# Second matmul of the expert FFN moved to split float32r operands, with double-buffered output weights and per-expert loops on ScalarE and VectorE

A Trainium2 kernel in raw Bass, reviewed for correctness before it was run.

## The reference

~~~python
import numpy as np
import jax
import jax.numpy as jnp
def _softmax(x, axis=-1):
    return jax.nn.softmax(x, axis=axis)
def _gelu(x):
    return jax.nn.gelu(x, approximate=True)
def _silu(x):
    return jax.nn.silu(x)
def _sigmoid(x):
    return jax.nn.sigmoid(x)
def _layernorm(x, axis=-1, eps=1e-05):
    m = jnp.mean(x, axis=axis, keepdims=True)
    v = jnp.var(x, axis=axis, keepdims=True)
    return (x - m) / jnp.sqrt(v + eps)
def _scatter_add(tgt, idx, src, axis=0):
    return tgt.at[idx].add(src)
def _segment_sum(src, seg, n):
    return jax.ops.segment_sum(src, seg, n)
kernel_name = 'mk_cond_seq_d1_seqx_r4_e78fef'
def setup_inputs(seed: int=0):
    np.random.seed(seed)
    _w = jnp.asarray
    def _rec_inputs():
        import jax
        import jax.numpy as jnp
        _rk = jax.random.key(seed)
        x = -0.0002928 + 1 * jax.random.normal(jax.random.fold_in(_rk, 1), (32, 64, 256), jnp.float32)
        _lenS = 64 - jax.random.randint(jax.random.fold_in(_rk, 7), (32,), 0, max(1, 64 // 4) + 1, jnp.int32)
        _lenS2 = 64 - jax.random.randint(jax.random.fold_in(_rk, 8), (32,), 0, max(1, 64 // 4) + 1, jnp.int32)
        itok_B_0_7 = jax.random.randint(jax.random.fold_in(_rk, 11), (32,), 0, 8, jnp.int32)
        return (x, itok_B_0_7)
    x, itok_B_0_7 = _rec_inputs()
    def _L0_cond_setup():
        import jax, jax.numpy as jnp
        import numpy as np
        E, H, I = (8, 256, 1024)
        B, S = (4, 256)
        LN_EPS = 1e-12
        key = jax.random.key(seed)
        ks = jax.random.split(key, 8)
        x = jax.random.normal(ks[0], (B, S, H), dtype=jnp.float32)
        expert_idx = jax.random.randint(ks[1], (B,), 0, E, dtype=jnp.int64)
        Wi = jax.random.normal(ks[2], (E, H, I), dtype=jnp.float32) * 0.02
        bi = jnp.zeros((E, I), dtype=jnp.float32)
        Wo = jax.random.normal(ks[3], (E, I, H), dtype=jnp.float32) * 0.02
        bo = jnp.zeros((E, H), dtype=jnp.float32)
        gamma = jnp.ones((E, H), dtype=jnp.float32)
        beta = jnp.zeros((E, H), dtype=jnp.float32)
        return {'input_tensor': x, 'expert_idx': expert_idx, 'Wi': Wi, 'bi': bi, 'Wo': Wo, 'bo': bo, 'gamma': gamma, 'beta': beta}
    _L0_cond_all = _L0_cond_setup()
    _L0_cond_in = {k: v for k, v in _L0_cond_all.items() if k in ('Wi', 'bi', 'Wo', 'bo', 'gamma', 'beta')}
    del _L0_cond_all
    return {'x': x, 'itok_B_0_7': itok_B_0_7, 'L0_cond_Wi': _L0_cond_in['Wi'], 'L0_cond_bi': _L0_cond_in['bi'], 'L0_cond_Wo': _L0_cond_in['Wo'], 'L0_cond_bo': _L0_cond_in['bo'], 'L0_cond_gamma': _L0_cond_in['gamma'], 'L0_cond_beta': _L0_cond_in['beta']}
def reference(x, itok_B_0_7, L0_cond_Wi, L0_cond_bi, L0_cond_Wo, L0_cond_bo, L0_cond_gamma, L0_cond_beta):
    import jax
    import jax.numpy as jnp
    def _L0_cond_ref(input_tensor, expert_idx, Wi, bi, Wo, bo, gamma, beta):
        import jax, jax.numpy as jnp
        import numpy as np
        E, H, I = (8, 256, 1024)
        B, S = (4, 256)
        LN_EPS = 1e-12
        Wi_b = Wi[expert_idx]
        bi_b = bi[expert_idx]
        Wo_b = Wo[expert_idx]
        bo_b = bo[expert_idx]
        g_b = gamma[expert_idx]
        be_b = beta[expert_idx]
        h = jax.nn.gelu(jnp.einsum('bsh,bhi->bsi', input_tensor, Wi_b) + bi_b[:, None, :], approximate=False)
        o = jnp.einsum('bsi,bih->bsh', h, Wo_b) + bo_b[:, None, :]
        r = o + input_tensor
        mu = jnp.mean(r, axis=-1, keepdims=True)
        var = jnp.mean(jnp.square(r - mu), axis=-1, keepdims=True)
        y = (r - mu) * jax.lax.rsqrt(var + LN_EPS)
        return y * g_b[:, None, :] + be_b[:, None, :]
    x = _L0_cond_ref(x, itok_B_0_7, L0_cond_Wi, L0_cond_bi, L0_cond_Wo, L0_cond_bo, L0_cond_gamma, L0_cond_beta)
    return x
_drawn_inputs = setup_inputs
def setup_inputs(seed=0):
    import zlib
    import numpy as np
    out = dict(_drawn_inputs(seed))
    spreads = {'L0_cond_bi': (0.0, 0.1),
     'L0_cond_bo': (0.0, 0.1),
     'L0_cond_gamma': (1.0, 0.2),
     'L0_cond_beta': (0.0, 0.1)}
    factors = {}
    for name, (base, spread) in spreads.items():
        noise = np.random.default_rng([zlib.crc32(name.encode()), seed]).standard_normal(out[name].shape)
        drawn = base * np.exp(spread * noise) if base else spread * noise
        out[name] = jnp.asarray(drawn.astype(out[name].dtype))
    for name, factor in factors.items():
        out[name] = (out[name] * factor).astype(out[name].dtype)
    return out
~~~

## The kernel before

This version passed the check below.

~~~python
from contextlib import ExitStack
import concourse.bass as bass
from concourse import mybir
FP32 = mybir.dt.float32
I32 = mybir.dt.int32
ALU = mybir.AluOpType
ACT = mybir.ActivationFunctionType
P = 128
LN_EPS = 1e-12
def expert_ffn(nc, x, idx, Wi, bi, Wo, bo, gamma, beta, out):
    B, S, H = x.shape
    E, _, I = Wi.shape
    PAIR = P // S
    HC, IC = H // P, I // P
    MAX_BLOCKS = (B + E) // PAIR
    TILES = MAX_BLOCKS + 2
    SLOTS_X = TILES * PAIR
    LN_STEPS = 4
    assert PAIR == 2
    T_SRC, T_VALID, T_EXPERT, T_BEGIN, T_END = 0, SLOTS_X, 2 * SLOTS_X, 3 * SLOTS_X, 3 * SLOTS_X + E
    T_ALL = 3 * SLOTS_X + 2 * E
    ctx = ExitStack()
    with ctx:
        def sb(name, shape, dt=FP32):
            return ctx.enter_context(nc.sbuf_tensor(name, shape, dt))
        def pb(name, shape, dt=FP32):
            return ctx.enter_context(nc.psum_tensor(name, shape, dt))
        def sem(name):
            return ctx.enter_context(nc.semaphore(name))
        wi = sb("wi", [P, E, HC, I])
        wo = sb("wo", [P, E, IC, H])
        x_in = sb("x_in", [P, 2, H])
        xs = sb("xs", [P, TILES + 1, H])
        xT = sb("xT", [P, 2, HC, P])
        h = sb("h", [P, IC, P])
        biT = sb("biT", [P, E * IC])
        bi_rows = sb("bi_rows", [E * IC, P])
        bo_bc = sb("bo_bc", [P, E, H])
        gamma_bc = sb("gamma_bc", [P, E, H])
        beta_bc = sb("beta_bc", [P, E, H])
        ident = sb("ident", [P, P])
        r = sb("r", [P, H])
        centred = sb("centred", [P, H])
        stats = sb("stats", [P, 6])
        meanvar = sb("meanvar", [P, 2])
        var_eps = sb("var_eps", [P, 1])
        minus_half = sb("minus_half", [P, 1])
        rstd = sb("rstd", [P, 1])
        scratch = sb("scratch", [P, 1])
        idx_i = sb("idx_i", [B, 1], I32)
        idx_f = sb("idx_f", [B, 1])
        expert_iota = sb("expert_iota", [B, E])
        slot_iota = sb("slot_iota", [B, SLOTS_X])
        sample_iota = sb("sample_iota", [B, 1])
        before = sb("before", [B, B])
        ones = sb("ones", [B, B])
        onehot = sb("onehot", [B, E])
        pairs_i = sb("pairs_i", [B, E], I32)
        halved_i = sb("halved_i", [B, E], I32)
        nblocks = sb("nblocks", [B, E])
        ends = sb("ends", [B, 2 * E])
        place = sb("place", [B, E])
        placed = sb("placed", [B, E])
        slot_of = sb("slot_of", [B, 1])
        perm = sb("perm", [B, SLOTS_X])
        table = sb("table", [1, T_ALL], I32)
        preact = pb("preact", [P, IC // 2, 512])
        sums = pb("sums", [P, 512])[:, 0:H]
        xT_ps = pb("xT_ps", [P, 512])
        tab_ps = pb("tab_ps", [P, 512])
        def xs_row(n):
            return xs[:, bass.ds(n, 1), :].rearrange("p o h -> p (o h)")
        def preact_chunk(c):
            return preact[:, c // 2, (c % 2) * P:(c % 2 + 1) * P]
        idx_loaded = sem("idx_loaded")
        bi_loaded = sem("bi_loaded")
        bo_loaded = sem("bo_loaded")
        rows_loaded = sem("rows_loaded")
        wi_loaded = [sem(f"wi_loaded{e}") for e in range(E)]
        wo_loaded = [sem(f"wo_loaded{e}") for e in range(E)]
        x_loaded = sem("x_loaded")
        x_loaded_1 = sem("x_loaded_1")
        const_step = sem("const_step")
        sort_step = sem("sort_step")
        ranked = sem("ranked")
        permuted = sem("permuted")
        table_ready = sem("table_ready")
        biT_ps_ready = sem("biT_ps_ready")
        biT_ready = sem("biT_ready")
        xT_ps_ready = sem("xT_ps_ready")
        xT_ready = sem("xT_ready")
        preact_ready = sem("preact_ready")
        gelu_done = sem("gelu_done")
        h_used = sem("h_used")
        x_biased = sem("x_biased")
        sums_free = sem("sums_free")
        ln_step = sem("ln_step")
        var_ready = sem("var_ready")
        rstd_ready = sem("rstd_ready")
        y_ready = sem("y_ready")
        stored = sem("stored")
        block = ctx.enter_context(nc.Block())
        def load_wi(eng, e):
            eng.dma_start(wi[:, e, :, :], Wi[e, :, :].rearrange("(k p) n -> p k n", p=P)).then_inc(wi_loaded[e], 16)
        def load_wo(eng, e):
            eng.dma_start(wo[:, e, :, :], Wo[e, :, :].rearrange("(c p) n -> p c n", p=P)).then_inc(wo_loaded[e], 16)
        def load_rows(eng, dst, src, done):
            eng.dma_start(dst[:, :, :].rearrange("p e h -> p (e h)"),
                          src.rearrange("e h -> (e h)").partition_broadcast(P)).then_inc(done, 16)
        def in_buffer(t):
            return int(isinstance(t, int) and t == 1)
        def entry(eng, at, hi, lo=0):
            return eng.value_load(table[0:1, bass.ds(at, 1)], min_val=lo, max_val=hi)
        def all_blocks(eng):
            return entry(eng, T_END + E - 1, MAX_BLOCKS, B // PAIR)
        @block.sync
        def _(sp):
            sp.dma_start(idx_i[:, :], idx.rearrange("(b o) -> b o", o=1)).then_inc(idx_loaded, 16)
            sp.dma_start(bi_rows[:, :], bi.rearrange("e (c p) -> (e c) p", p=P)).then_inc(bi_loaded, 16)
            sp.wait_ge(table_ready, 1)
            def load_block(t):
                b0 = entry(sp, PAIR * t, B - 1)
                b1 = entry(sp, PAIR * t + 1, B - 1)
                if not isinstance(t, int):
                    sp.wait_ge(x_biased, t)
                elif t > 1:
                    sp.wait_ge(x_biased, 1 if t == 2 else t)
                for half, b in enumerate((b0, b1)):
                    sp.dma_start(x_in[half * S:(half + 1) * S, in_buffer(t), :],
                                 x[bass.ds(b, 1), :, :].rearrange("o s h -> (o s) h")).then_inc(x_loaded_1 if in_buffer(t) else x_loaded, 16)
            load_block(0)
            load_block(1)
            load_wo(sp, 0)
            load_block(2)
            load_rows(sp, gamma_bc, gamma, rows_loaded)
            load_block(3)
            load_rows(sp, beta_bc, beta, rows_loaded)
            for e in range(E):
                if e + 1 < E:
                    load_wi(sp, e + 1)
                    load_wo(sp, e + 1)
                begin = entry(sp, T_BEGIN + e, MAX_BLOCKS)
                first = sp.snap(begin + (begin < 1) + (begin < 2))
                end = entry(sp, T_END + e, MAX_BLOCKS)
                with sp.If(first < end):
                    with sp.Fori(first + 2, end + 2) as t:
                        load_block(t)
                    sp.nop()
                with sp.Else():
                    sp.nop()
        @block.gpsimd
        def _(pool):
            nc.gpsimd.iota(expert_iota[:, :], [[1, E]], base=0, channel_multiplier=0,
                           allow_small_or_imprecise_dtypes=True).then_inc(const_step, 1)
            nc.gpsimd.iota(slot_iota[:, :], [[1, SLOTS_X]], base=0, channel_multiplier=0,
                           allow_small_or_imprecise_dtypes=True).then_inc(const_step, 1)
            nc.gpsimd.iota(sample_iota[:, :], [[0, 1]], base=0, channel_multiplier=1,
                           allow_small_or_imprecise_dtypes=True).then_inc(const_step, 1)
            nc.gpsimd.memset(ones[:, :], 1.0).then_inc(const_step, 1)
            nc.gpsimd.memset(ident[:, :], 0.0).then_inc(const_step, 1)
            nc.gpsimd.memset(minus_half[:, :], -0.5).then_inc(const_step, 1)
            pool.wait_ge(const_step, 6)
            nc.gpsimd.affine_select(out=before[:, :], in_=ones[:, :], compare_op=ALU.is_gt, fill=0.0, base=0,
                                    pattern=[[1, B]], channel_multiplier=-1).then_inc(const_step, 1)
            nc.gpsimd.affine_select(out=ident[:, :], in_=ident[:, :], compare_op=ALU.not_equal, fill=1.0, base=0,
                                    pattern=[[-1, P]], channel_multiplier=1).then_inc(const_step, 1)
            pool.wait_ge(table_ready, 1)
            blocks = all_blocks(pool)
            with pool.Fori(0, blocks) as j:
                pool.wait_ge(var_ready, j + 1)
                nc.gpsimd.tensor_tensor(rstd[:, :], var_eps[:, :], minus_half[:, :], ALU.pow).then_inc(rstd_ready, 1)
                pool.wait_ge(y_ready, j + 1)
                b0 = entry(pool, j * PAIR, B - 1)
                pool.dma_start(out[bass.ds(b0, 1), :, :].rearrange("o s h -> (o s) h"),
                               xs_row(j + 1)[0:S, :]).then_inc(stored, 16)
                b1 = entry(pool, j * PAIR + 1, B - 1)
                valid = entry(pool, j * PAIR + (T_VALID + 1), 1)
                with pool.If(valid > 0):
                    pool.dma_start(out[bass.ds(b1, 1), :, :].rearrange("o s h -> (o s) h"),
                                   xs_row(j + 1)[S:P, :]).then_inc(stored, 16)
                with pool.Else():
                    pool.nop()
            pool.wait_ge(stored, 16 * B)
        @block.scalar
        def _(act):
            load_wi(act, 0)
            load_rows(act, bo_bc, bo, bo_loaded)
            act.sem_inc(gelu_done, IC)
            act.sem_inc(h_used, IC)
            act.wait_ge(const_step, 8)
            nc.scalar.activation(scratch[:, :], minus_half[:, :], ACT.Gelu)
            act.wait_ge(table_ready, 1)
            act.wait_ge(biT_ready, 1)
            blocks = all_blocks(act)
            with act.Fori(0, blocks) as j:
                e = entry(act, j * PAIR + T_EXPERT, E - 1)
                for c in range(IC):
                    if c % 2 == 0:
                        act.wait_ge(preact_ready, j * IC + (c + 2))
                    act.wait_ge(h_used, j * IC + (c + 1))
                    nc.scalar.activation(h[:, c, :], preact_chunk(c), ACT.Gelu,
                                         bias=biT[:, bass.ds(e * IC + c, 1)]).then_inc(gelu_done, 1)
        @block.vector
        def _(dve):
            steps = [0]
            def chain(ins):
                steps[0] += 1
                ins.then_inc(sort_step, 1)
                dve.wait_ge(sort_step, steps[0])
            dve.wait_ge(idx_loaded, 16)
            dve.wait_ge(const_step, 8)
            chain(nc.vector.tensor_copy(idx_f[:, :], idx_i[:, :]))
            chain(nc.vector.tensor_scalar(onehot[:, :], expert_iota[:, :], idx_f[:, 0:1], None, ALU.is_equal))
            dve.wait_ge(ranked, 1)
            chain(nc.vector.tensor_scalar(pairs_i[:, :], tab_ps[0:B, E:2 * E], float(PAIR - 1), None, ALU.add))
            chain(nc.vector.tensor_scalar(halved_i[:, :], pairs_i[:, :], 1, None, ALU.logical_shift_right))
            chain(nc.vector.tensor_copy(nblocks[:, :], halved_i[:, :]))
            chain(nc.vector.tensor_tensor_scan(ends[:, E:2 * E], ones[:, 0:E], nblocks[:, :], 0.0, ALU.mult, ALU.add))
            chain(nc.vector.tensor_tensor(ends[:, 0:E], ends[:, E:2 * E], nblocks[:, :], ALU.subtract))
            chain(nc.vector.scalar_tensor_tensor(place[:, :], ends[:, 0:E], float(PAIR), tab_ps[0:B, 0:E],
                                                 ALU.mult, ALU.add))
            chain(nc.vector.tensor_tensor(placed[:, :], place[:, :], onehot[:, :], ALU.mult))
            chain(nc.vector.reduce_sum(slot_of[:, :], placed[:, :], mybir.AxisListType.X))
            chain(nc.vector.tensor_scalar(perm[:, :], slot_iota[:, :], slot_of[:, 0:1], None, ALU.is_equal))
            dve.wait_ge(permuted, 1)
            chain(nc.vector.tensor_copy(table[0:1, T_BEGIN:T_ALL], ends[0:1, :]))
            nc.vector.tensor_copy(table[0:1, 0:T_BEGIN], tab_ps[0:1, 2 * E:2 * E + 3 * SLOTS_X]).then_inc(table_ready, 1)
            dve.wait_ge(table_ready, 1)
            dve.wait_ge(biT_ps_ready, 1)
            nc.vector.tensor_copy(biT[:, :], tab_ps[:, 256:256 + E * IC]).then_inc(biT_ready, 1)
            def take_xT(t):
                dve.wait_ge(xT_ps_ready, t + 1)
                nc.vector.tensor_copy(xT[:, bass.ds(t % 2, 1), :, :].rearrange("p o k n -> p (o k n)"),
                                      xT_ps[:, 0:H]).then_inc(xT_ready, 1)
                e = entry(dve, t * PAIR + T_EXPERT, E - 1)
                nc.vector.tensor_tensor(xs_row(t + 1), x_in[:, in_buffer(t), :], bo_bc[:, bass.ds(e, 1), :].rearrange("p o h -> p (o h)"),
                                        ALU.add).then_inc(x_biased, 1)
            def layer_norm(n):
                e = entry(dve, n * PAIR + (T_EXPERT - PAIR), E - 1)
                dve.wait_ge(x_biased, n)
                dve.wait_ge(h_used, n * IC + IC)
                row = xs_row(n)
                nc.vector.tensor_tensor(r[:, :], sums, row, ALU.add).then_inc(sums_free, 1)
                dve.wait_ge(sums_free, n + 1)
                nc.vector.bn_stats(stats[:, :], r[:, :]).then_inc(ln_step, 1)
                dve.wait_ge(ln_step, n * LN_STEPS + 1)
                dve.sem_inc(ln_step, 1)
                nc.vector.bn_aggr(meanvar[:, :], stats[:, :]).then_inc(ln_step, 1)
                dve.wait_ge(ln_step, n * LN_STEPS + 3)
                dve.wait_ge(rows_loaded, 16 * 2)
                nc.vector.tensor_scalar(var_eps[:, :], meanvar[:, 1:2], LN_EPS, None, ALU.add).then_inc(var_ready, 1)
                nc.vector.scalar_tensor_tensor(centred[:, :], r[:, :], meanvar[:, 0:1],
                                               gamma_bc[:, bass.ds(e, 1), :].rearrange("p o h -> p (o h)"),
                                               ALU.subtract, ALU.mult).then_inc(ln_step, 1)
                dve.wait_ge(ln_step, n * LN_STEPS + 4)
                dve.wait_ge(rstd_ready, n)
                nc.vector.scalar_tensor_tensor(row, centred[:, :], rstd[:, 0:1],
                                               beta_bc[:, bass.ds(e, 1), :].rearrange("p o h -> p (o h)"),
                                               ALU.mult, ALU.add).then_inc(y_ready, 1)
            dve.sem_inc(sums_free, 1)
            dve.sem_inc(ln_step, LN_STEPS)
            dve.wait_ge(bo_loaded, 16)
            blocks = all_blocks(dve)
            take_xT(0)
            take_xT(1)
            with dve.Fori(0, blocks) as j:
                take_xT(j + 2)
                with dve.If(j > 0):
                    layer_norm(j)
                with dve.Else():
                    dve.nop()
            layer_norm(blocks)
        @block.tensor
        def _(pe):
            pe.wait_ge(const_step, 8)
            pe.wait_ge(sort_step, 2)
            nc.tensor.matmul(tab_ps[0:B, 0:E], before[:, :], onehot[:, :], start=True, stop=True)
            nc.tensor.matmul(tab_ps[0:B, E:2 * E], ones[:, :], onehot[:, :], start=True, stop=True).then_inc(ranked, 1)
            pe.wait_ge(sort_step, 11)
            for n, column in enumerate((sample_iota, ones, idx_f)):
                at = 2 * E + n * SLOTS_X
                last = nc.tensor.matmul(tab_ps[0:1, at:at + SLOTS_X], column[:, 0:1], perm[:, :], start=True, stop=True)
            last.then_inc(permuted, 1)
            pe.wait_ge(bi_loaded, 16)
            pe.wait_ge(table_ready, 1)
            nc.tensor.transpose(tab_ps[:, 256:256 + E * IC], bi_rows[:, :],
                                ident[0:E * IC, 0:E * IC]).then_inc(biT_ps_ready, 1)
            def transpose_x(t):
                if isinstance(t, int):
                    pe.wait_ge(x_loaded_1 if t else x_loaded, 16 * PAIR)
                else:
                    pe.wait_ge(x_loaded, t * (16 * PAIR))
                if not isinstance(t, int) or t > 0:
                    pe.wait_ge(xT_ready, t)
                for k in range(HC):
                    last = nc.tensor.transpose(xT_ps[:, k * P:(k + 1) * P],
                                               x_in[:, in_buffer(t), k * P:(k + 1) * P], ident[:, :])
                last.then_inc(xT_ps_ready, 1)
            def first_product(j, e):
                pe.wait_ge(xT_ready, j + 1)
                for c in range(IC):
                    if c % 2 == 0:
                        pe.wait_ge(gelu_done, j * IC + (c + 2))
                    for k in range(HC):
                        last = nc.tensor.matmul(preact_chunk(c), wi[:, e, k, c * P:(c + 1) * P],
                                                xT[:, bass.ds(j % 2, 1), k, :].rearrange("p o n -> p (o n)"),
                                                start=(k == 0), stop=(k == HC - 1))
                    last.then_inc(preact_ready, 1)
            def second_product(n):
                pe.wait_ge(sums_free, n)
                e = entry(pe, n * PAIR + (T_EXPERT - PAIR), E - 1)
                for c in range(IC):
                    pe.wait_ge(gelu_done, n * IC + (c + 1))
                    nc.tensor.matmul(sums, h[:, c, :],
                                     wo[:, bass.ds(e, 1), c, :].rearrange("p o n -> p (o n)"),
                                     start=(c == 0), stop=(c == IC - 1)).then_inc(h_used, 1)
            transpose_x(0)
            transpose_x(1)
            for e in range(E):
                begin = entry(pe, T_BEGIN + e, MAX_BLOCKS)
                end = entry(pe, T_END + e, MAX_BLOCKS)
                with pe.If(begin < end):
                    pe.wait_ge(wi_loaded[e], 16)
                    with pe.Fori(begin, end) as j:
                        first_product(j, e)
                        transpose_x(j + 2)
                        pe.wait_ge(wo_loaded[e], 16)
                        with pe.If(j > 0):
                            second_product(j)
                        with pe.Else():
                            pe.nop()
                    pe.nop()
                with pe.Else():
                    pe.nop()
            second_product(all_blocks(pe))
INPUTS = ["x", "itok_B_0_7", "L0_cond_Wi", "L0_cond_bi", "L0_cond_Wo", "L0_cond_bo", "L0_cond_gamma", "L0_cond_beta"]
def kernel(**inputs):
    import numpy as np
    import concourse.bacc as bacc
    from concourse.bass_utils import run_bass_kernel_spmd
    nc = bacc.Bacc("TRN2", target_bir_lowering=False, num_devices=1)
    arrays, args = {}, []
    for name in INPUTS:
        a = np.ascontiguousarray(inputs[name])
        arrays[name + "_dram"] = a
        args.append(nc.dram_tensor(name + "_dram", a.shape, mybir.dt.from_np(a.dtype), kind="ExternalInput").ap())
    y = nc.dram_tensor("y_dram", inputs["x"].shape, FP32, kind="ExternalOutput").ap()
    expert_ffn(nc, *args, y)
    result = run_bass_kernel_spmd(nc, [arrays], core_ids=[0])
    return result.results[0]["y_dram"]
~~~

## The change

The second product is rebuilt from single-pass float32r matmuls. Each operand is split into a rounded high part and a rounded remainder, and three products (hi·hi, hi·lo, lo·hi) accumulate in PSUM to recover near-fp32 accuracy. ScalarE makes the high parts with Copy activations and VectorE makes the remainders by subtraction, once per expert for `Wo` and in two halves per block for `h`. To pay for the extra buffers, `Wo` is no longer fully resident but streams through two slots. ScalarE and VectorE therefore walk the blocks expert by expert, as TensorE already did.

~~~diff
--- before.py
+++ after.py
@@ -1,8 +1,9 @@
 from contextlib import ExitStack
 import concourse.bass as bass
 from concourse import mybir
 FP32 = mybir.dt.float32
+FP32R = mybir.dt.float32r
 I32 = mybir.dt.int32
 ALU = mybir.AluOpType
 ACT = mybir.ActivationFunctionType
 P = 128
@@ -14,8 +15,9 @@
     HC, IC = H // P, I // P
     MAX_BLOCKS = (B + E) // PAIR
     TILES = MAX_BLOCKS + 2
     SLOTS_X = TILES * PAIR
+    HALF = IC // 2
     LN_STEPS = 4
     assert PAIR == 2
     T_SRC, T_VALID, T_EXPERT, T_BEGIN, T_END = 0, SLOTS_X, 2 * SLOTS_X, 3 * SLOTS_X, 3 * SLOTS_X + E
     T_ALL = 3 * SLOTS_X + 2 * E
@@ -27,13 +29,17 @@
             return ctx.enter_context(nc.psum_tensor(name, shape, dt))
         def sem(name):
             return ctx.enter_context(nc.semaphore(name))
         wi = sb("wi", [P, E, HC, I])
-        wo = sb("wo", [P, E, IC, H])
+        wo_in = sb("wo_in", [P, 2, IC, H])
+        wo_hi = sb("wo_hi", [P, 2, IC, H], FP32R)
+        wo_lo = sb("wo_lo", [P, 2, IC, H], FP32R)
         x_in = sb("x_in", [P, 2, H])
         xs = sb("xs", [P, TILES + 1, H])
         xT = sb("xT", [P, 2, HC, P])
         h = sb("h", [P, IC, P])
+        h_hi = sb("h_hi", [P, IC, P], FP32R)
+        h_lo = sb("h_lo", [P, IC, P], FP32R)
         biT = sb("biT", [P, E * IC])
         bi_rows = sb("bi_rows", [E * IC, P])
         bo_bc = sb("bo_bc", [P, E, H])
         gamma_bc = sb("gamma_bc", [P, E, H])
@@ -76,9 +82,11 @@
         bi_loaded = sem("bi_loaded")
         bo_loaded = sem("bo_loaded")
         rows_loaded = sem("rows_loaded")
         wi_loaded = [sem(f"wi_loaded{e}") for e in range(E)]
-        wo_loaded = [sem(f"wo_loaded{e}") for e in range(E)]
+        wo_loaded = [sem(f"wo_loaded{s}") for s in range(2)]
+        wo_hi_done = sem("wo_hi_done")
+        wo_lo_done = sem("wo_lo_done")
         x_loaded = sem("x_loaded")
         x_loaded_1 = sem("x_loaded_1")
         const_step = sem("const_step")
         sort_step = sem("sort_step")
@@ -90,8 +98,10 @@
         xT_ps_ready = sem("xT_ps_ready")
         xT_ready = sem("xT_ready")
         preact_ready = sem("preact_ready")
         gelu_done = sem("gelu_done")
+        h_hi_done = sem("h_hi_done")
+        h_lo_done = sem("h_lo_done")
         h_used = sem("h_used")
         x_biased = sem("x_biased")
         sums_free = sem("sums_free")
         ln_step = sem("ln_step")
@@ -102,9 +112,11 @@
         block = ctx.enter_context(nc.Block())
         def load_wi(eng, e):
             eng.dma_start(wi[:, e, :, :], Wi[e, :, :].rearrange("(k p) n -> p k n", p=P)).then_inc(wi_loaded[e], 16)
         def load_wo(eng, e):
-            eng.dma_start(wo[:, e, :, :], Wo[e, :, :].rearrange("(c p) n -> p c n", p=P)).then_inc(wo_loaded[e], 16)
+            if e >= 2:
+                eng.wait_ge(wo_lo_done, e - 1)
+            eng.dma_start(wo_in[:, e % 2, :, :], Wo[e, :, :].rearrange("(c p) n -> p c n", p=P)).then_inc(wo_loaded[e % 2], 16)
         def load_rows(eng, dst, src, done):
             eng.dma_start(dst[:, :, :].rearrange("p e h -> p (e h)"),
                           src.rearrange("e h -> (e h)").partition_broadcast(P)).then_inc(done, 16)
         def in_buffer(t):
@@ -186,21 +198,42 @@
             load_wi(act, 0)
             load_rows(act, bo_bc, bo, bo_loaded)
             act.sem_inc(gelu_done, IC)
             act.sem_inc(h_used, IC)
+            act.sem_inc(h_lo_done, 2)
             act.wait_ge(const_step, 8)
             nc.scalar.activation(scratch[:, :], minus_half[:, :], ACT.Gelu)
             act.wait_ge(table_ready, 1)
             act.wait_ge(biT_ready, 1)
-            blocks = all_blocks(act)
-            with act.Fori(0, blocks) as j:
+            def split_wo(e):
+                act.wait_ge(wo_loaded[e % 2], 16 * (e // 2 + 1))
+                if e >= 2:
+                    act.wait_ge(h_used, entry(act, T_END + e - 2, MAX_BLOCKS) * IC + IC)
+                nc.scalar.activation(wo_hi[:, e % 2, :, :], wo_in[:, e % 2, :, :], ACT.Copy).then_inc(wo_hi_done, 1)
+            def gelu_block(j):
                 e = entry(act, j * PAIR + T_EXPERT, E - 1)
                 for c in range(IC):
                     if c % 2 == 0:
                         act.wait_ge(preact_ready, j * IC + (c + 2))
-                    act.wait_ge(h_used, j * IC + (c + 1))
+                    if c % HALF == 0:
+                        act.wait_ge(h_lo_done, j * 2 + (c // HALF + 1))
                     nc.scalar.activation(h[:, c, :], preact_chunk(c), ACT.Gelu,
                                          bias=biT[:, bass.ds(e * IC + c, 1)]).then_inc(gelu_done, 1)
+                for m in range(2):
+                    act.wait_ge(gelu_done, j * IC + (IC + (m + 1) * HALF))
+                    act.wait_ge(h_used, j * IC + (m + 1) * HALF)
+                    nc.scalar.activation(h_hi[:, m * HALF:(m + 1) * HALF, :], h[:, m * HALF:(m + 1) * HALF, :],
+                                         ACT.Copy).then_inc(h_hi_done, 1)
+            for e in range(E):
+                split_wo(e)
+                begin = entry(act, T_BEGIN + e, MAX_BLOCKS)
+                end = entry(act, T_END + e, MAX_BLOCKS)
+                with act.If(begin < end):
+                    with act.Fori(begin, end) as j:
+                        gelu_block(j)
+                    act.nop()
+                with act.Else():
+                    act.nop()
         @block.vector
         def _(dve):
             steps = [0]
             def chain(ins):
@@ -259,18 +292,36 @@
                                                ALU.mult, ALU.add).then_inc(y_ready, 1)
             dve.sem_inc(sums_free, 1)
             dve.sem_inc(ln_step, LN_STEPS)
             dve.wait_ge(bo_loaded, 16)
-            blocks = all_blocks(dve)
+            def split_wo(e):
+                dve.wait_ge(wo_hi_done, e + 1)
+                nc.vector.tensor_tensor(wo_lo[:, e % 2, :, :], wo_in[:, e % 2, :, :],
+                                        wo_hi[:, e % 2, :, :].bitcast(FP32), ALU.subtract).then_inc(wo_lo_done, 1)
+            def split_h(j):
+                for m in range(2):
+                    dve.wait_ge(h_hi_done, j * 2 + (m + 1))
+                    nc.vector.tensor_tensor(h_lo[:, m * HALF:(m + 1) * HALF, :], h[:, m * HALF:(m + 1) * HALF, :],
+                                            h_hi[:, m * HALF:(m + 1) * HALF, :].bitcast(FP32),
+                                            ALU.subtract).then_inc(h_lo_done, 1)
             take_xT(0)
             take_xT(1)
-            with dve.Fori(0, blocks) as j:
-                take_xT(j + 2)
-                with dve.If(j > 0):
-                    layer_norm(j)
+            for e in range(E):
+                split_wo(e)
+                begin = entry(dve, T_BEGIN + e, MAX_BLOCKS)
+                end = entry(dve, T_END + e, MAX_BLOCKS)
+                with dve.If(begin < end):
+                    with dve.Fori(begin, end) as j:
+                        take_xT(j + 2)
+                        split_h(j)
+                        with dve.If(j > 0):
+                            layer_norm(j)
+                        with dve.Else():
+                            dve.nop()
+                    dve.nop()
                 with dve.Else():
                     dve.nop()
-            layer_norm(blocks)
+            layer_norm(all_blocks(dve))
         @block.tensor
         def _(pe):
             pe.wait_ge(const_step, 8)
             pe.wait_ge(sort_step, 2)
@@ -308,13 +359,18 @@
                     last.then_inc(preact_ready, 1)
             def second_product(n):
                 pe.wait_ge(sums_free, n)
                 e = entry(pe, n * PAIR + (T_EXPERT - PAIR), E - 1)
+                pe.wait_ge(wo_lo_done, e + 1)
+                s = pe.snap(e % 2)
                 for c in range(IC):
-                    pe.wait_ge(gelu_done, n * IC + (c + 1))
-                    nc.tensor.matmul(sums, h[:, c, :],
-                                     wo[:, bass.ds(e, 1), c, :].rearrange("p o n -> p (o n)"),
-                                     start=(c == 0), stop=(c == IC - 1)).then_inc(h_used, 1)
+                    if c % HALF == 0:
+                        pe.wait_ge(h_lo_done, n * 2 + (c // HALF + 1))
+                    for k, (hc, w) in enumerate(((h_hi, wo_hi), (h_hi, wo_lo), (h_lo, wo_hi))):
+                        last = nc.tensor.matmul(sums, hc[:, c, :],
+                                                w[:, bass.ds(s, 1), c, :].rearrange("p o n -> p (o n)"),
+                                                start=(c == 0 and k == 0), stop=(c == IC - 1 and k == 2))
+                    last.then_inc(h_used, 1)
             transpose_x(0)
             transpose_x(1)
             for e in range(E):
                 begin = entry(pe, T_BEGIN + e, MAX_BLOCKS)
@@ -323,9 +379,8 @@
                     pe.wait_ge(wi_loaded[e], 16)
                     with pe.Fori(begin, end) as j:
                         first_product(j, e)
                         transpose_x(j + 2)
-                        pe.wait_ge(wo_loaded[e], 16)
                         with pe.If(j > 0):
                             second_product(j)
                         with pe.Else():
                             pe.nop()
~~~

## The check

The check is the build for the chip, then a run in the instruction-level simulator with its race detector on. The run must end, and the outputs must be finite and agree with the reference within bounds. The ways it can end:

A. it passes
B. a data race: two accesses to the same memory (SBUF, PSUM or DRAM) that nothing orders, a PSUM bank conflict among them
C. a semaphore race: a wait that different increments can meet, or an increment or clear that is not ordered with a wait and can change what the wait sees
D. deadlock or hang: instructions wait on each other for ever, whether the build finds the cycle, the simulator stops, or the run times out
E. NaN or inf turns up in an output or on the way
F. wrong values: finite, but they differ from the reference by more than the check allows
G. a read of memory that was never written or still holds another tile's data, or an access out of bounds
H. the build refuses the kernel: no space, an operand or instruction that the hardware rules do not allow, or a check of the builder such as low-precision accumulation
I. the chip stops the program with an error

## The review, before the run

Sizes: IC = 8, HALF = 4, MAX_BLOCKS = 20, TILES = 22. Block j's second product is `second_product(j+1)`.

**Space.** `wi` takes 64 KiB per partition and the three `wo_*` buffers 48 KiB. `xs` takes 23 KiB, the broadcast rows 24 KiB and the three `h` buffers 12 KiB. The total is about 180 KiB, below the roughly 208 KiB usable. PSUM stays at seven banks.

**`h`.** ScalarE writes it and reads it for `h_hi`; VectorE reads it for `h_lo`.
- `h_lo_done` starts at 2, so block j half m brings it to 2j+m+3.
- The next gelu waits for `j * 2 + (c // HALF + 1)`, which is exactly the previous block's half. Safe.
- The Copy waits for `gelu_done` at j·8+8+4(m+1), so its four chunks are finished.

**`h_hi`, `h_lo`.** TensorE reads both.
- `h_used` starts at 8 and reaches n·8+c+1 after chunk c of `second_product(n)`. The increment sits on the third matmul.
- The Copy's wait of j·8+4(m+1) covers the reads of block j-1.
- VectorE inherits that order through `h_hi_done`, which has no offset and waits for 2j+m+1.
- TensorE waits for n·2+m+1, which is block n-1. Safe.

**`wo_in`.** `load_wo(e)` waits for `wo_lo_done >= e-1`, so `split_wo(e-2)` is complete. That also covers ScalarE's read, through `wo_hi_done`. Loads e and e+2 share a semaphore but are never in flight together, so 16·(e//2+1) is unambiguous.

**`wo_hi`, `wo_lo`.** ScalarE waits for `h_used >= END[e-2]*8+8`, meaning every second product of experts up to e-2 has finished. VectorE's write follows `wo_hi_done`. TensorE waits for `wo_lo_done >= e+1`, which implies the high part too. An empty expert is still ordered by the reload chain.

**Preset semaphores.** ScalarE presets `h_lo_done` and `h_used`. VectorE and TensorE increment them only after a chain through `h_hi_done`, which follows the presets. No wait can be met by a different set of increments.

**Progress.** This deserves the least trust, because SP now blocks on `wo_lo_done`.
- In block j, VectorE's `split_h(j)` needs ScalarE's `h_hi`, which needs `second_product(j)`.
- That product needs only `split_h(j-1)`, `layer_norm(j-1)`, `first_product(j)` and `transpose_x(j+2)`.
- None of these needs gelu of block j, so there is no cycle.
- SP at expert e needs `split_wo(e-1)`. That depends on blocks before END[e-2], whose x tiles up to END[e-2]+1 were issued in SP's iteration e-2 or preloaded.
- One empty interior expert k: `split_wo(k+1)` waits on the product in the first block of k+1. Its x tile needs only `split_wo(k)`, so it clears.
- Two adjacent empty interior experts could close a cycle between SP, ScalarE and TensorE. With 32 draws over 8 experts, a given pair is empty with chance 0.75^32, about 1e-4.
- An empty expert 0 sticks at `load_block(3)`. The earlier version had the same dependency through `wi_loaded[1]`, and it passed.
- Tail: `layer_norm(all_blocks(dve))` pairs with the final `second_product`, and all counts line up.

**PSUM.** One accumulation group per block: start at c=0,k=0 and stop at c=7,k=2. Nothing else uses the `sums` bank, and `sums_free` orders reuse. `preact` handling is unchanged.

**Operands.** All four matmul operands are produced by instructions with float32r output, so they are rounded. VectorE reads the high parts through `.bitcast(FP32)`. M=128, N=256, and output is fp32. `pe.snap(e % 2)` stays in 0..1 for a size-2 dimension. The nested `If`/`Fori` repeats TensorE's existing form.

**Numerics.** The remainder is taken against the value actually stored, so rounding in the high part is compensated. Only lo·lo and the rounding of lo are lost, near fp32 level. Every `h_hi`/`h_lo` chunk is written before it is read.

Chances: A 86%, B 2%, C 2%, D 3%, E 0.5%, F 2%, G 0.5%, H 3.5%, I 0.5%.
Forecast: A

## The result

The version passed the check.

## Which parts matter

Each of these was run through the same check:

- the change without its part at lines 194 to 203 (from `blocks = all_blocks(act)`) of the kernel before: deadlocked ("DeadlockException: Deadlock detected! / simulate(): machine quiescent with 7 timeline(s) still parked — deadlock: /   core 0 I-1176: parked on SemWait { wait: SyncWait { sync_type: semaphore, id: 114, ant_name: Some("wo_hi_done"), wait_mode: sem_ge_imm, wait_value: Some(1), wait_reg: None }, receive_overhead_ns: 7 }")

## Why

The version holds because each new buffer has one writer and its reuse is tied to the last reader by a counted wait.

**`wo_in` slots.** SP refills a slot only after `eng.wait_ge(wo_lo_done, e - 1)`. The count reaches e-1 when VectorE has finished `split_wo(e-2)`, which itself followed ScalarE's Copy through `wo_hi_done`. Both readers of the slot are then done. A bound one lower would let the DMA land while those readers were still active (not run).

**`wo_hi` and `wo_lo` slots.** ScalarE overwrites a high slot after `act.wait_ge(h_used, entry(act, T_END + e - 2, MAX_BLOCKS) * IC + IC)`. `h_used` is preset to 8 and `second_product(n)` raises it to 8n+8, so the wait means every product of experts up to e-2 is finished. VectorE's earlier read of the slot is covered by the reload: `wo_loaded` cannot reach its next multiple of 16 before `wo_lo_done`. Dropping the trailing `+ IC` would release the slot one product early if expert e-1 is empty (not run).

**`h`, `h_hi`, `h_lo`.** The next gelu waits on `h_lo_done` at 2j+m+1. With the preset of 2, that is the previous block's half m. The Copy waits on `h_used` at 8j+4(m+1), which is chunk 3 or 7 of `second_product(j)`, the last reader of that half. Without `act.sem_inc(h_lo_done, 2)` the first gelu would wait for a `split_h(0)` that itself needs that gelu (not run).

**Matched loops.** VectorE's `split_wo` waits for a count that only ScalarE's `split_wo` raises. The run with a part left out shows this. In VectorE's program the waiter is `dve.wait_ge(wo_hi_done, e + 1)` at e = 0, after `take_xT(1)` and before the first block loop. The only increment, `.then_inc(wo_hi_done, 1)`, sat in the ScalarE part that was left out. ScalarE went from its `biT_ready` wait straight into the old loop. VectorE therefore waited for an increment that no instruction made, and the message shows that wait with value 1. It is a missing producer, not a cycle.

**Progress.** In block j, `split_h(j)` needs `second_product(j)`. That product needs `split_h(j-1)`, `layer_norm(j-1)`, `first_product(j)` and `transpose_x(j+2)`, and behind them the weight loads and the split of block j-1's `Wo`. None of these needs block j's gelu, so no cycle runs through it. The loading queue is a separate question, taken up below.

**Numerics.** The low part subtracts `wo_hi[:, e % 2, :, :].bitcast(FP32)`, the value actually stored, so rounding in the high part is put back. The three products form one accumulation group: `start` is true only at c=0, k=0. A `start` at every chunk would discard the earlier chunks, since the Trainium skill's PSUM page says `first_mm` clears the written-bits and overwrites.

**Not settled.** The left-out run tests the pairing of the two engines, not any single wait. No error figure is shown, so the margin of the three-product sum is unknown, as is what two products would give.

The passing inputs also do not clear every routing. Suppose experts k and k+1 are both empty, with k at least 1, k+3 below 8, and the next block B at least 2.
- In SP's iteration k+2, `load_wo(k+3)` comes before x tile B+2 and waits for `split_wo(k+1)`.
- On ScalarE, `split_wo(k+1)` waits for `second_product(B)`.
- On TensorE, `second_product(B)` comes after `transpose_x(B+2)`, which waits for that x tile.

This is a cycle that the version before, whose `load_wo` had no wait, did not have (not run).

## On a chip

The pass leaves open how the chip rounds and multiplies float32r operands, on which the accuracy of the three-product split rests; nothing shown settles this. It also covers only the expert assignment that was drawn, and from the code another routing could hang.

## The review in hindsight

The forecast of A was right. The deciding step was Progress: listing what `second_product(j)` needs and finding that "None of these needs gelu of block j, so there is no cycle". The counts for `h_lo_done`, `h_used` and `wo_lo_done`, worked with the presets where there are any, closed the race suspicions.

Two places were thinner than the rest. The review says two adjacent empty experts "could close a cycle" and prices "a given pair" at about 1e-4, without tracing the cycle. Tracing `load_wo` ahead of the x loads in SP's loop shows a real cycle, for any of the pairs (1,2) to (4,5) that has at least two blocks before it and a block after it, so the total chance is about four times that figure. It is still small enough not to change the forecast.

The line "so they are rounded" was taken from the output dtype alone. No line of the kernel shows what rounding the write applies.

## What to carry to other kernels

When a stage is split across two engines that walk the same loop, check that both run the producing and consuming step on every trip, empty ones included: here, leaving out one engine's half parked the other on its first wait for that half's count. When a fully resident buffer becomes a two-slot stream, write down for each slot every reader, on every engine, and the exact count that proves each is done, presets included. Then follow the loading queue in code order, because a new wait in it also holds back every load behind it.
